# A change to a kernel

A Trainium2 kernel in raw Bass. Each change is traced through the code before it is run; then its result is given, and at the end why.

## The inputs

The reference program's inputs, by name, type and shape:

~~~text
x: float32 [16, 1024, 512]
ctx_1024: float32 [16, 64, 512]
fside_Bx16_0: float32 [16, 16]
L0_xattn_ln1_w: float32 [512]
L0_xattn_ln1_b: float32 [512]
L0_xattn_ln2_w: float32 [512]
L0_xattn_ln2_b: float32 [512]
L0_xattn_Wq: float32 [512, 1024]
L0_xattn_Wkv: float32 [512, 2048]
L0_xattn_Wout: float32 [1024, 512]
L0_ffn_weight: float32 [512, 512]
L0_ffn_aux_weight1: float32 [512, 512]
L0_ffn_aux_weight2: float32 [512, 512]
L0_ffn_bias: float32 [512]
~~~

## The kernel

This version passes the check below. Parts that the changes do not touch are left out, as marked.

~~~python
from contextlib import ExitStack
import numpy as np
import concourse.bass as bass
from concourse import mybir
F32 = mybir.dt.float32
F32R = mybir.dt.float32r
ALU = mybir.AluOpType
ACT = mybir.ActivationFunctionType
AX_X = mybir.AxisListType.X
P = 128
BANK = 512
EPS = 1e-5
B, ROWS, D = 16, 1024, 512
CTX, H, DH = 64, 16, 64
INNER = H * DH
PAIRS = H // 2
DC = D // P
TPB = ROWS // P
T = B * TPB
# ... lines 20 to 29 stand in the diff
            return ctx.enter_context(nc.sbuf_tensor(name, [P, cols], dt))
        def sem(name):
            return ctx.enter_context(nc.semaphore(name))
        M_hi, M_lo = sb("M_hi", DC * INNER, F32R), sb("M_lo", DC * INNER, F32R)
        N_hi, N_lo = sb("N_hi", PAIRS * D, F32R), sb("N_lo", PAIRS * D, F32R)
        Wq_hi, Wq_lo = sb("Wq_hi", PAIRS * D, F32R), sb("Wq_lo", PAIRS * D, F32R)
        Wo_hi, Wo_lo = sb("Wo_hi", PAIRS * D, F32R), sb("Wo_lo", PAIRS * D, F32R)
        W3_hi, W3_lo = sb("W3_hi", DC * D, F32R), sb("W3_lo", DC * D, F32R)
        bd = sb("bd", PAIRS * 2 * P, F32R)
        ku_hi, ku_lo = sb("ku_hi", PAIRS * CTX, F32R), sb("ku_lo", PAIRS * CTX, F32R)
        xT_hi, xT_lo = sb("xT_hi", D, F32R), sb("xT_lo", D, F32R)
        x2T_hi, x2T_lo = sb("x2T_hi", D, F32R), sb("x2T_lo", D, F32R)
        with nc.sbuf_tensor("stage_more", [P, 4 * D], F32) as stage_more:
            pass
        pT_hi, pT_lo = sb("pT_hi", INNER, F32R), sb("pT_lo", INNER, F32R)
        half_ones = [sb(f"half_ones{i}", P, F32R) for i in range(2)]
        ident = sb("ident", P)
        ffn_bias_row = sb("ffn_bias_row", D)
        fs = sb("fs", B * PAIRS)
        F_fac = sb("F_fac", B * PAIRS)
        U_fac = sb("U_fac", B * PAIRS)
# ... lines 51 to 58 stand in the diff
        row_sum = [sb(f"row_sum{i}", H) for i in range(2)]
        row_inv = [sb(f"row_inv{i}", H) for i in range(2)]
        area = sb("area", 15 * D)
        def carve():
            at = [0]
            def take(cols):
                at[0] += cols
                assert at[0] <= 15 * D
                return area[:, at[0] - cols:at[0]]
            return take
        take = carve()
        stage = [take(2 * D) for _ in range(3)]
        ctx_in = [take(D) for _ in range(3)]
        kv_out = [take(D) for _ in range(2)]
        ln1_w_row, ln1_b_row, ln2_w_row, ln2_b_row = (take(D) for _ in range(4))
# ... lines 74 to 89 stand in the diff
        def passes(eng, ps, pairs, wait_lo=None, last=True):
            n = 0
            for sh, _, mh, ml in pairs:
                for mv in (mh, ml):
                    mm = eng.matmul(ps, sh, mv, start=(n == 0), stop=False)
                    n += 1
            if wait_lo:
                wait_lo()
            for k, (_, sl, mh, _) in enumerate(pairs):
                mm = eng.matmul(ps, sl, mh, start=False, stop=(k == len(pairs) - 1))
            return mm
        RING_W = 5
        stage = stage + [stage_more[:, i * 2 * D:(i + 1) * 2 * D] for i in range(2)]
        wk_v = wkv.rearrange("(k p) (s n) -> s k p n", p=P, s=2)
        pairs_of = lambda w: w.rearrange("(g k p) n -> g p k n", p=P, k=2)
        A1, A2, W = pairs_of(aux1T), pairs_of(aux2), pairs_of(ffn_wT)
        WQ, WO = pairs_of(wqT), pairs_of(wout)
# ... lines 107 to 113 left out
        WQ_FIRST = len(chunks)
        chunks += [(WQ[g], Wq_hi, Wq_lo, g * 1024, "w3") for g in range(4)]
        chunks += [(WO[g], Wo_hi, Wo_lo, g * 1024, "k") for g in range(4)]
        CHUNKS = len(chunks)
        turn_bank, prod_ps = banks[0:4], banks[4:8]
        CTX_TILES = B * CTX // P
# ... lines 120 to 134 stand in the diff
            steps += [("kv", n)] + beside.get(n, [])
        kv_where = lambda n: (n // 16, (n // 8) % 2, n % 8)
# ... lines 137 to 142 stand in the diff
            "s_cbn", "s_cag", "s_cv", "s_crs", "s_cz", "s_czw", "s_czb"))
        s_a12, s_w3, s_turn = ([sem(f"{n}{w}") for w in ("", "_hi", "_lo")] for n in ("s_a12", "s_w3", "s_turn"))
        s_kv, s_kvo = sem("s_kv"), sem("s_kvo")
        s_kvst = [sem(f"s_kvst{i}") for i in range(2)]
        def evacuated(step, i):
            if step == "turn":
                cut = lambda y: y.rearrange("p (k r) -> p k r", k=DC)
                return [cut(y[:, :])[:, :, i * P:(i + 1) * P] for y in (N_hi, N_lo)] + [cut(turn_bank[i % 4][:])]
            hi, lo, col = (Wq_hi, Wq_lo, 2048) if step == "a12" else (W3_hi, W3_lo, 0)
            return [y[:, col + i * D:col + (i + 1) * D] for y in (hi, lo)] + [prod_ps[i][:]]
        sems_of = {"a12": s_a12, "w3": s_w3, "turn": s_turn}
        def setup_sp(sp):
            def load_chunk(c):
                at_least(sp, s_slo, c - RING_W + 1)
                dst, src = stage[c % RING_W], chunks[c][0]
                if len(src.shape) == 3:
                    dst = dst.rearrange("p (k n) -> p k n", k=2)
                sp.dma_start(dst, src).then_inc(s_stage[c % RING_W], 16)
            def load_row(row, dst, s):
                sp.dma_start(dst, row.rearrange("(a n) -> a n", a=1).to_broadcast([P, D])).then_inc(s, 16)
# ... lines 163 to 165 left out
            load_row(ln1_w, ln1_w_row, s_ln1)
            load_row(ln1_b, ln1_b_row, s_ln1)
            load_chunk(3)
            sp.dma_start(ident[:], ident_in).then_inc(s_ident, 16)
            for c in range(4, 10):
                load_chunk(c)
            load_row(ln2_w, ln2_w_row, s_rows)
            load_row(ln2_b, ln2_b_row, s_rows)
            load_row(ffn_bias, ffn_bias_row[:], s_rows)
            sp.dma_start(fs[:], fs_cols).then_inc(s_rows, 16)
            for c in range(10, 15):
                load_chunk(c)
            for step, i in steps:
                if step == "split" and 10 <= i and i + RING_W < CHUNKS:
                    load_chunk(i + RING_W)
                if step == "kv":
                    which, half, p = kv_where(i)
                    sp.wait_ge(s_kvo, i + 1)
                    sp.dma_start(kv_scratch[which, p, :, half * 8:half * 8 + 8, :],
                                 kv_out[i % 2].rearrange("p (b j) -> p b j", b=8)).then_inc(s_kvst[i % 2], 16)
                if step == "k0":
                    for q in s_kvst:
                        sp.wait_ge(q, 16 * 8)
                    sp.wait_ge(s_fold, 4)
                    load_k(sp, 0)
                if step == "x0":
# ... lines 192 to 199 stand in the diff
            ctx_t = ctx_rows.rearrange("(n p) d -> n p d", p=P)
            for i in range(3):
                pool.dma_start(ctx_in[i], ctx_t[i]).then_inc(s_ctx[i], 16)
            pool.wait_ge(s_const, 1)
            for step, i in steps:
                if step == "load":
                    pool.wait_ge(s_turn[0], i - 2)
                    pool.dma_start(ctx_in[i % 3], ctx_t[i]).then_inc(s_ctx[i % 3], 16)
                if step == "stats":
                    pool.wait_ge(s_cv, i + 1)
                    at_least(pool, s_cz, i)
                    pool.tensor_tensor(rs1[:], var1[:], minus_half[:], ALU.pow).then_inc(s_crs, 1)
                if step == "norm":
# ... lines 213 to 216 left out
                    pool.tensor_tensor(z, z, ln1_w_row, ALU.mult).then_inc(s_czw, 1)
                    pool.wait_ge(s_czw, i + 1)
                    pool.tensor_tensor(z, z, ln1_b_row, ALU.add).then_inc(s_czb, 1)
                if step == "k0":
                    pool.wait_ge(s_fac, 3)
                    k_prepare_pool(pool, 0)
                    ku_split_lo(pool, 0)
                if step == "x0":
                    pow1(pool, 0)
        def setup_act(act):
# ... lines 227 to 234 stand in the diff
                        act.wait_ge(s_w3[0], 4)
                    if gate == "k":
                        act.wait_ge(s_kv, 16)
                    act.copy(hi[:, col:col + 1024], stage[i % RING_W]).then_inc(s_shi, 1)
                if step in sems_of:
                    made, to_hi, _ = sems_of[step]
                    hi, _, ps = evacuated(step, i)
                    act.wait_ge(made, i + 1)
                    act.copy(hi, ps).then_inc(to_hi, 1)
                if step == "kv":
                    act.wait_ge(s_kv, i + 1)
                    at_least(act, s_kvst[i % 2], 16 * (i // 2))
                    act.copy(kv_out[i % 2], prod_ps[i % 4][:]).then_inc(s_kvo, 1)
                if step == "k0":
                    k_prepare_act(act, 0)
        def setup_dve(dve):
# ... lines 251 to 257 left out
            for step, i in steps:
                if step == "stats":
                    at_least(dve, s_cz, i)
                    dve.wait_ge(s_ctx[i % 3], 16 * (i // 3 + 1))
                    dve.bn_stats(bn1[:], ctx_in[i % 3]).then_inc(s_cbn, 1)
                    dve.wait_ge(s_cbn, i + 1)
                    dve.bn_aggr(mv1[:], bn1[:]).then_inc(s_cag, 1)
                    dve.wait_ge(s_cag, i + 1)
                    dve.tensor_scalar(var1[:], mv1[:, 1:2], EPS, None, ALU.add).then_inc(s_cv, 1)
                if step == "norm":
                    dve.wait_ge(s_crs, i + 1)
                    dve.tensor_scalar(ctx_in[i % 3], ctx_in[i % 3], mv1[:, 0:1], rs1[:, 0:1],
                                      ALU.subtract, ALU.mult).then_inc(s_cz, 1)
                if step == "split":
                    _, hi, lo, col, _ = chunks[i]
                    src = stage[i % RING_W]
                    dve.wait_ge(s_shi, i + 1)
                    dve.tensor_tensor(lo[:, col:col + 1024], src, hi[:, col:col + 1024].bitcast(F32),
                                      ALU.subtract).then_inc(s_slo, 1)
                if step in sems_of:
                    _, to_hi, to_lo = sems_of[step]
                    hi, lo, ps = evacuated(step, i)
                    dve.wait_ge(to_hi, i + 1)
                    dve.tensor_tensor(lo, ps, hi.bitcast(F32), ALU.subtract).then_inc(to_lo, 1)
                if step == "fold":
                    c = WQ_FIRST + i
                    src = stage[c % RING_W]
# ... lines 285 to 287 left out
                    dve.wait_ge(s_stage[c % RING_W], 16 * (c // RING_W + 1))
                    for k in range(2):
                        at_least(dve, s_bq, 2 * i + k)
                        dve.scalar_tensor_tensor(out=ctx_in[2], in0=src[:, k * D:(k + 1) * D], scalar=1.0,
                                                 in1=ln2_b_row, op0=ALU.mult, op1=ALU.mult,
                                                 accum_out=bq[:, 2 * i + k:2 * i + k + 1]).then_inc(s_bq, 1)
# ... lines 294 to 299 stand in the diff
                    v = lambda a: a[:].rearrange("p (b q) -> p b q", q=PAIRS)
                    dve.tensor_tensor(v(U_fac), v(F_fac), bq[:].unsqueeze(1).to_broadcast([P, B, PAIRS]),
                                      ALU.mult).then_inc(s_fac, 1)
                    dve.wait_ge(s_fac, 2)
                    dve.scalar_tensor_tensor(out=U_fac[:], in0=fs[:], scalar=SCALE, in1=U_fac[:],
                                             op0=ALU.mult, op1=ALU.add).then_inc(s_fac, 1)
                if step == "k0":
# ... lines 307 to 313 stand in the diff
                    ks = (2 * i, 2 * i + 1)
                    st = lambda y, k: y[:, k * D + m * P:k * D + (m + 1) * P]
                    mo = lambda y, k: y[:, k * D:(k + 1) * D]
                    pe.wait_ge(s_shi, 2 * i + 2)
                    for m in range(4):
# ... lines 319 to 327 left out
                if step == "w3":
# ... lines 329 to 331 left out
                    st = lambda y, k: y[:, 2048 + k * D + i * P:2048 + k * D + (i + 1) * P]
                    mo = lambda y, k: y[:, 2048 + k * D:2048 + (k + 1) * D]
                    passes(pe, prod_ps[i][:], [(st(M_hi, k), st(M_lo, k), mo(Wq_hi, k), mo(Wq_lo, k))
                                               for k in range(DC)]).then_inc(s_w3[0], 1)
                if step == "turn":
                    if i == 0:
                        pe.wait_ge(s_ident, 16)
                    at_least(pe, s_turn[2], i - 3)
                    pe.wait_ge(s_czb, i + 1)
                    for k in range(DC):
                        tr = pe.transpose(turn_bank[i % 4][:, k * P:(k + 1) * P], ctx_in[i % 3][:, k * P:(k + 1) * P], ident[:])
                    tr.then_inc(s_turn[0], 1)
                if step == "kv":
# ... lines 345 to 347 left out
                    if i == 16:
                        pe.wait_ge(s_slo, WQ_FIRST)
# ... lines 350 to 353 left out
                    else:
                        pe.wait_ge(s_kvo, i - 3)
                    w = (M_hi, M_lo) if which else (Wo_hi, Wo_lo)
                    st = lambda y, k: y[:, k * INNER + p * P:k * INNER + (p + 1) * P]
                    mo = lambda y, k: y[:, k * 1024 + half * BANK:k * 1024 + (half + 1) * BANK]
                    passes(pe, prod_ps[i % 4][:], [(st(w[0], k), st(w[1], k), mo(N_hi, k), mo(N_lo, k))
                                                   for k in range(DC)]).then_inc(s_kv, 1)
        two = lambda name: [sem(f"{name}{i}") for i in range(2)]
# ... lines 362 to 370 stand in the diff
        s_pT, s_pTh, s_pTl = two("s_pT"), two("s_pTh"), two("s_pTl")
        s_o, s_x2, s_f, s_fb, s_th, s_y = (sem(n) for n in ("s_o", "s_x2", "s_f", "s_fb", "s_th", "s_y"))
        s_m, s_mh, s_mr, s_mq, s_mlg, s_mlv = (sem(n) for n in ("s_m", "s_mh", "s_mr", "s_mq", "s_mlg", "s_mlv"))
        s_n, s_nh, s_nl = sem("s_n"), sem("s_nh"), sem("s_nl")
        s_bi, s_bs = two("s_bi"), sem("s_bs")
        s_ku, s_ks, s_kuh, s_kh, s_kp = (sem(n) for n in ("s_ku", "s_ks", "s_kuh", "s_kh", "s_kp"))
        s_kul = sem("s_kul")
        s_vh, s_vp = sem("s_vh"), sem("s_vp")
        heads = lambda a: a.rearrange("p (h j) -> p h j", j=CTX)
        half_of = lambda a, q: a[:, q * BANK:(q + 1) * BANK]
# ... lines 381 to 385 left out
            return bd[:, (2 * p + part) * P:(2 * p + part + n) * P]
        def dense(y, half):
            return y[half * DH:(half + 1) * DH, :].rearrange("p (q j) -> p q j", j=CTX)
        def of_batch(y, b):
            return y[:, bass.ds(b * PAIRS, PAIRS)].unsqueeze(2).to_broadcast([P, PAIRS, CTX])
# ... lines 391 to 396 stand in the diff
            src = kv_scratch[which].rearrange("q p b j -> b p q j")[bass.ds(b, 1)].rearrange("o p q j -> (o p) q j")
            sp.dma_start(kvf.rearrange("p (q j) -> p q j", j=CTX), src).then_inc(s, 16)
        def load_k(sp, b):
            at_least(sp, s_vp, b)
            load_kv(sp, 0, b, s_kin)
        def load_v(sp, b):
            sp.wait_ge(s_kp, b + 1)
            load_kv(sp, 1, b, s_vin)
        def k_prepare_pool(pool, b):
            pool.wait_ge(s_kin, 16 * b + 16)
            q = lambda a: a.rearrange("p (q j) -> p q j", j=CTX)
            pool.tensor_tensor(q(kus), q(kvf), of_batch(U_fac, b), ALU.mult).then_inc(s_ku, 1)
            pool.wait_ge(s_ku, b + 1)
            pool.tensor_tensor(q(kvf), q(kvf), of_batch(F_fac, b), ALU.mult).then_inc(s_ks, 1)
        def ku_split_lo(pool, b):
            pool.wait_ge(s_kuh, b + 1)
            pool.tensor_tensor(ku_lo[:], kus, ku_hi[:].bitcast(F32), ALU.subtract).then_inc(s_kul, 1)
        def diag_lo(dve, s_hi, s_done, b):
            dve.wait_ge(s_hi, b + 1)
            for half in range(2):
                last = dve.tensor_tensor(diag(1, half), dense(kvf, half), diag(0, half).bitcast(F32), ALU.subtract)
            last.then_inc(s_done, 1)
        def k_prepare_act(act, b):
            at_least(act, s_bi[1], b)
            act.wait_ge(s_ku, b + 1)
            act.copy(ku_hi[:], kus).then_inc(s_kuh, 1)
            at_least(act, s_n, 8 * b)
            act.wait_ge(s_ks, b + 1)
            for half in range(2):
                last = act.copy(diag(0, half), dense(kvf, half))
            last.then_inc(s_kh, 1)
        def v_prepare_act(act, b):
            act.wait_ge(s_vin, 16 * b + 16)
            act.wait_ge(s_m, 16 * b + 16)
            for half in range(2):
                last = act.copy(diag(0, half), dense(kvf, half))
# ... lines 433 to 447 left out
        def fold_m_pe(pe, b8, cs, free=lambda c: None):
            for c in cs:
# ... lines 450 to 456 left out
                for i in range(2):
                    p = 2 * g + i
                    st = lambda y: y[:, p * D + dc * P:p * D + (dc + 1) * P]
# ... lines 460 to 463 left out
        def bias_pe(pe, b8):
            pe.wait_ge(s_kul, b8 // 8 + 1)
            for half in range(2):
                pe.matmul(bias_ps[half][:], half_ones[half][:], ku_hi[:], start=True, stop=False)
                pe.matmul(bias_ps[half][:], half_ones[half][:], ku_lo[:], start=False, stop=True).then_inc(s_bi[half], 1)
        def m_act(act, b8, cs):
            for c in cs:
                act.wait_ge(s_m, 2 * b8 + c + 1)
                if c % 2 == 0:
# ... lines 473 to 475 left out
                    act.copy(in_pairs(m_cross[k % 2]), m_ps(c, 1)).then_inc(s_mq, 1)
                act.copy(m_part(M_hi, c), m_ps(c, 0)).then_inc(s_mh, 1)
        def m_dve(dve, b8, cs):
            for c in cs:
# ... lines 480 to 486 left out
                dve.tensor_tensor(rest, m_ps(c, 0), m_part(M_hi, c, F32), ALU.subtract).then_inc(s_mr, 1)
                if c % 2:
                    dve.wait_ge(s_mr, 2 * b8 + c + 1)
                    dve.tensor_tensor(m_part(M_lo, c), m_ps(c, 1), rest, ALU.add).then_inc(s_mlv, 1)
        def m_pool(pool, b8, ks):
            for k in ks:
                pool.wait_ge(s_mr, 2 * b8 + 2 * k + 1)
                pool.wait_ge(s_mq, b8 + k + 1)
                pool.tensor_tensor(m_part(M_lo, 2 * k), in_pairs(m_rest_g[k % 2]), in_pairs(m_cross[k % 2]),
                                   ALU.add).then_inc(s_mlg, 1)
        def fold_n_pe(pe, b8, ps, free):
            pe.wait_ge(s_vp, b8 // 8 + 1)
            for p in ps:
# ... lines 500 to 503 left out
                mo = lambda y: y[:, p * D:(p + 1) * D]
                passes(pe, fold_ps[p % 4][:], [(bd_cols(p, 0), bd_cols(p, 1), mo(Wo_hi), mo(Wo_lo))]).then_inc(s_n, 1)
        def fold_hi(act, b8, cs, produced, done, dst):
            for c in cs:
                act.wait_ge(produced, b8 + c + 1)
                act.copy(dst(c), fold_ps[c % 4][:]).then_inc(done, 1)
        def fold_lo(dve, b8, cs, produced, done, hi, lo):
            for c in cs:
                dve.wait_ge(produced, b8 + c + 1)
                dve.tensor_tensor(lo(c), fold_ps[c % 4][:], hi(c).bitcast(F32), ALU.subtract).then_inc(done, 1)
        def bias_copy(dve, b8):
            for half in range(2):
                dve.wait_ge(s_bi[half], b8 // 8 + 1)
                last = dve.tensor_copy(bias.rearrange("p (q s j) -> p q s j", s=2, j=CTX)[:, :, half, :],
                                       bias_ps[half][:].rearrange("p (q j) -> p q j", j=CTX))
            last.then_inc(s_bs, 1)
        n_cols = lambda y, c: y[:, c * D:(c + 1) * D]
        N_fold = (s_nh, s_nl, lambda c: n_cols(N_hi, c), lambda c: n_cols(N_lo, c))
        def layernorm_stats(dve, src, bn, mv, var, s_bn_, s_ag_, s_var_, u, mul, add, between=None):
            dve.bn_stats(bn[:], src).then_inc(s_bn_, 1)
            dve.wait_ge(s_bn_, u + 1)
            if between:
                between()
            dve.bn_aggr(mv[:], bn[:]).then_inc(s_ag_, 1)
            dve.wait_ge(s_ag_, u + 1)
            dve.tensor_scalar(var[:], mv[:, 1:2], mul, add, ALU.mult, ALU.add).then_inc(s_var_, 1)
        def turn(pe, ps, src, s):
            for k in range(4):
                tr = pe.transpose(ps[:, k * P:(k + 1) * P], src[:, k * P:(k + 1) * P], ident[:])
            tr.then_inc(s, 1)
        def ln1_stats(dve, u, r, between=None):
# ... lines 535 to 559 stand in the diff
                        attn=not known or 1 <= t <= T, chain=not known or t >= 2,
                        fold_m=m == 7 and (not known or t + 1 < T), fold_n=m == 0 and (not known or t < T),
                        more=not known or t + TPB < T)
        def ended(t, m):
            back = [2]
            if isinstance(t, int):
                back = [] if t < 2 or t == T else [2] if t < T else [3, 2]
            return [(t - k, (m - k) % RING) for k in back]
        def slot_sp(sp, t, m):
            has = parts(t, m)
            if has["more"] and m == 2:
                load_k(sp, (t + 6) // 8)
            if has["chain"]:
                sp.wait_ge(s_y, t - 1)
# ... lines 574 to 579 stand in the diff
        def slot_pe(pe, t, m):
            has = parts(t, m)
            first = isinstance(t, int) and t == 0
            attn_first = isinstance(t, int) and t == T
            if has["scores"]:
                pe.wait_ge(s_xTh, t + 1)
                for q in range(2):
                    if m == 0:
                        pe.wait_ge(s_mlg, t + 4 * q + 4)
                        pe.wait_ge(s_mlv, t + 4 * q + 4)
                        m_bank_read(pe, t, 12 + q)
                    if m == 1:
                        pe.wait_ge(s_nl, t + 4 + q)
                    at_least(pe, s_sb[q], t)
                    mo = lambda y, k: y[:, k * INNER + q * BANK:k * INNER + (q + 1) * BANK]
# ... lines 595 to 604 stand in the diff
                st = lambda y, k: y[:, k * P:(k + 1) * P]
                mo = lambda y, k: y[:, k * D:(k + 1) * D]
                def before_lo():
                    if has["fold_m"]:
                        fold_m_pe(pe, t + 1, (0, 1), lambda c: pe.wait_ge(s_sb[c], t + 1))
                    pe.wait_ge(s_x2Tl, t - 1)
# ... lines 611 to 617 stand in the diff
            if has["attn"]:
                if m == 1:
                    pe.wait_ge(s_nl, t + 7)
                for q in range(2):
                    pe.wait_ge(s_p[q], t)
                    at_least(pe, s_pTl[q], t - 1)
                    turn(pe, pT_ps[q], half_of(S[(m - 1) % 2], q), s_pT[q])
            if has["chain"] and not attn_first:
                chain()
            if has["attn"]:
# ... lines 628 to 634 stand in the diff
                              lambda c: pe.wait_ge(s_pTl[c - 2], t))
                    if quarter == 0:
                        pe.wait_ge(s_bs, t // 8 + 1)
                if has["attn"]:
                    q, ks = quarter // 2, (2 * quarter, 2 * quarter + 1)
                    pe.wait_ge(s_pTh[q], t)
                    for k in ks:
                        for mv in (N_hi, N_lo):
                            pe.matmul(O_ps[:], pT_hi[:, k * P:(k + 1) * P], n_cols(mv, k),
                                      start=(k == 0 and mv is N_hi), stop=False)
                    pe.wait_ge(s_pTl[q], t)
                    for k in ks:
# ... lines 647 to 658 stand in the diff
            first = isinstance(t, int) and t == 0
            attn_first = isinstance(t, int) and t == T
            def exp(q):
                act.wait_ge(s_sub[q], t + 1)
                s = half_of(S[m % 2], q)
                act.activation(s, s, ACT.Exp).then_inc(s_ex[q], 1)
            def x2T_hi_part():
                act.wait_ge(s_x2T, t - 1)
                at_least(act, s_f, t - 2)
                act.copy(x2T_hi[:], x2T_ps[:]).then_inc(s_x2Th, 1)
            if has["chain"] and not attn_first:
                x2T_hi_part()
            if has["attn"]:
                at_least(act, s_o, t - 1)
                for q in range(2):
                    act.wait_ge(s_pT[q], t)
                    act.copy(half_of(pT_hi, q), pT_ps[q][:]).then_inc(s_pTh[q], 1)
            if has["chain"] and attn_first:
                x2T_hi_part()
            if has["scores"]:
                exp(0)
                if first:
                    fold_hi(act, t, range(4), s_n, s_nh, N_fold[2])
                exp(1)
            if has["fold_n"] and not first:
                v_prepare_act(act, t // 8)
            if has["more"] and m == 4:
                k_prepare_act(act, (t + 4) // 8)
            if has["fold_m"]:
                m_act(act, t + 1, range(10))
            for u, _ in ended(t, m):
                act.wait_ge(s_fb, u + 1)
                act.activation(hid, hid, ACT.Tanh).then_inc(s_th, 1)
# ... lines 692 to 698 stand in the diff
                fold_hi(act, t, range(4 * first, 8), s_n, s_nh, N_fold[2])
        def slot_dve(dve, t, m):
            has = parts(t, m)
            first = isinstance(t, int) and t == 0
            r2 = (m - 2) % RING
            attn_first = isinstance(t, int) and t == T
            def x2T_lo_part():
                dve.wait_ge(s_x2Th, t - 1)
                at_least(dve, s_f, t - 2)
                dve.tensor_tensor(x2T_lo[:], x2T_ps[:], x2T_hi[:].bitcast(F32), ALU.subtract).then_inc(s_x2Tl, 1)
            def pT_lo_part():
                at_least(dve, s_o, t - 1)
                for q in range(2):
                    dve.wait_ge(s_pTh[q], t)
                    dve.tensor_tensor(half_of(pT_lo, q), pT_ps[q][:], half_of(pT_hi, q).bitcast(F32),
                                      ALU.subtract).then_inc(s_pTl[q], 1)
# ... lines 715 to 728 stand in the diff
                                  ALU.max).then_inc(s_mx[q], 1)
            if has["chain"]:
                dve.wait_ge(s_o, t - 1)
                dve.tensor_tensor(xr[r2], O_ps[:], xr[r2], ALU.add).then_inc(s_x2, 1)
                if attn_first:
                    pT_lo_part()
                dve.wait_ge(s_x2, t - 1)
                layernorm_stats(dve, xr[r2], bn2, mv2, var2, s_bn2, s_ag2, s_var2, t - 2, 1.0, EPS,
                                (lambda: read_scores(0)) if has["scores"] else None)
            elif has["scores"]:
# ... lines 739 to 748 stand in the diff
                read_scores(1)
            for u, _ in ended(t, m)[:-1]:
                add_bias(u)
            if has["chain"] and not attn_first:
# ... lines 753 to 763 stand in the diff
                x2T_lo_part()
            if has["fold_n"] and not first:
# ... lines 766 to 772 stand in the diff
                m_dve(dve, t + 1, range(2))
            if has["scores"]:
                for q in range(2):
                    hs = slice(q * H2, (q + 1) * H2)
                    dve.wait_ge(s_ex[q], t + 1)
                    dve.tensor_reduce(row_sum[m % 2][:, hs], heads(half_of(S[m % 2], q)), AX_X, ALU.add).then_inc(s_sum[q], 1)
                    if has["fold_m"]:
                        m_dve(dve, t + 1, range(2 + 2 * q, 4 + 2 * q))
                    dve.wait_ge(s_sum[q], t + 1)
                    dve.reciprocal(row_inv[m % 2][:, hs], row_sum[m % 2][:, hs]).then_inc(s_inv[q], 1)
            for u, _ in ended(t, m)[-1:]:
                add_bias(u)
            if has["more"] and m == 4:
                diag_lo(dve, s_kh, s_kp, (t + 4) // 8)
# ... lines 787 to 793 stand in the diff
                fold_lo(dve, t, range(8), *N_fold)
        def slot_pool(pool, t, m):
            has = parts(t, m)
            def by_head(q, row, op, s_wait, s_done):
                s = heads(half_of(S[m % 2], q))
                pool.wait_ge(s_wait[q], t + 1)
                pool.tensor_tensor(s, s, row[m % 2][:, q * H2:(q + 1) * H2].unsqueeze(2).to_broadcast([P, H2, CTX]),
# ... lines 801 to 807 stand in the diff
            if has["following"]:
                pow1(pool, t + 1)
            if has["scores"]:
                by_head(1, row_max, ALU.subtract, s_mx, s_sub)
            if has["fold_m"]:
                m_pool(pool, t + 1, range(1))
            if has["scores"]:
                by_head(0, row_inv, ALU.mult, s_inv, s_p)
            if has["fold_m"]:
                m_pool(pool, t + 1, range(1, 3))
            if has["scores"]:
                by_head(1, row_inv, ALU.mult, s_inv, s_p)
            if has["fold_m"]:
                m_pool(pool, t + 1, range(3, 5))
            for u, r2 in ended(t, m):
                pool.wait_ge(s_th, u + 1)
                pool.tensor_tensor(xr[r2], xr[r2], hid, ALU.add).then_inc(s_y, 1)
            if has["fold_m"]:
# ... lines 826 to 830 left out
        def run(eng, slot):
# ... lines 832 to 836 left out
            for t in range(T - 6, T + 2):
                slot(eng, t, t % TPB)
        with nc.Block() as block:
            @block.sync
            def _(sp):
                setup_sp(sp)
                run(sp, slot_sp)
                for r in range(RING):
                    sp.wait_ge(s_xout[r], 16 * (T // RING))
# ... lines 846 to 870 stand in the diff
                run(dve, slot_dve)
            @block.gpsimd
            def _(pool):
                setup_pool(pool)
                m_pool(pool, 0, range(8))
                run(pool, slot_pool)
def kernel(x, ctx_1024, fside_Bx16_0, L0_xattn_ln1_w, L0_xattn_ln1_b, L0_xattn_ln2_w, L0_xattn_ln2_b,
           L0_xattn_Wq, L0_xattn_Wkv, L0_xattn_Wout, L0_ffn_weight, L0_ffn_aux_weight1, L0_ffn_aux_weight2,
           L0_ffn_bias):
    import concourse.bacc as bacc
    from concourse.bass_utils import run_bass_kernel_spmd
    fs_cols = np.ascontiguousarray(
        np.repeat(np.asarray(fside_Bx16_0).reshape(B, PAIRS, 2).transpose(2, 0, 1).reshape(2, 1, B * PAIRS), P // 2, axis=1)
# ... lines 884 to 889 stand in the diff
        "ln2_w": np.ascontiguousarray(L0_xattn_ln2_w), "ln2_b": np.ascontiguousarray(L0_xattn_ln2_b),
        "wqT": np.ascontiguousarray(np.asarray(L0_xattn_Wq).T),
        "wkv": np.ascontiguousarray(L0_xattn_Wkv), "wout": np.ascontiguousarray(L0_xattn_Wout),
        "ffn_wT": np.ascontiguousarray(np.asarray(L0_ffn_weight).T),
        "aux1T": np.ascontiguousarray(np.asarray(L0_ffn_aux_weight1).T),
        "aux2": np.ascontiguousarray(L0_ffn_aux_weight2),
        "ffn_bias": np.ascontiguousarray(L0_ffn_bias),
        "ident_in": np.eye(P, dtype=np.float32),
# ... lines 898 to 901 left out
    out = nc.dram_tensor("y_dram", (B, ROWS, D), F32, kind="ExternalOutput").ap()
    build(nc, *args, out)
    r = run_bass_kernel_spmd(nc, [{f"{name}_dram": a for name, a in arrays.items()}], core_ids=[0])
    return r.results[0]["y_dram"]
~~~

## The check

Each version is built for the chip and then run in the instruction-level simulator with its race detector on. The run must end, and the outputs must be finite and agree with the reference within bounds. A version can fail by a data race, a semaphore race, a deadlock, NaN or inf, wrong values, a read of memory that it has not written, or a refusal by the build. The simulator fills memory that was never written with NaN and refuses most reads of bytes that still belong to an earlier tile.

## Change 1, to the kernel above

~~~diff
--- before.py
+++ after.py
@@ -20,10 +20,11 @@
 RING = 4
 SCALE = DH ** -0.5
 assert DH == CTX == P // 2 and D == BANK and INNER == 2 * BANK and TPB == 8 and TPB % RING == 0
-def build(nc, x, ctx_rows, fs_cols, ln1_w, ln1_b, ln2_w, ln2_b, wqT, wkv, wout, ffn_wT, aux1T, aux2,
+def build(nc, x, x_turned, ctx_rows, fs_cols, ln1_w, ln1_b, ln2_w, ln2_b, wqT, wkv, wout, ffn_wT, aux1T, aux2,
           ffn_bias, ident_in, out):
     kv_scratch = nc.dram_tensor("kv_scratch", (2, PAIRS, P, B, CTX), F32, kind="Internal").ap()
     x_t = x.rearrange("b (n p) d -> (b n) p d", p=P)
+    xT_t = x_turned
     out_t = out.rearrange("b (n p) d -> (b n) p d", p=P)
     with ExitStack() as ctx:
         def sb(name, cols, dt=F32):
@@ -51,8 +52,8 @@
         bq = sb("bq", PAIRS)
         minus_half = sb("minus_half", 1)
         zero_col = sb("zero_col", 1)
-        bn1, bn2 = sb("bn1", 6), sb("bn2", 6)
-        mv1, mv2 = sb("mv1", 2), sb("mv2", 2)
+        bn1, bn2, bn_w = sb("bn1", 6), sb("bn2", 6), sb("bn_w", 6)
+        mv1, mv2, mv_w = sb("mv1", 2), sb("mv2", 2), sb("mv_w", 2)
         var1, var2 = sb("var1", 1), sb("var2", 1)
         rs1, rs2 = sb("rs1", 1), sb("rs2", 1)
         row_max = [sb(f"row_max{i}", H) for i in range(2)]
@@ -74,16 +75,17 @@
         take = carve()
         xr = [take(D) for _ in range(RING)]
         S = [take(INNER) for _ in range(2)]
-        xn, x2n, hid = take(D), take(D), take(D)
+        xT = [take(D) for _ in range(2)]
+        hid = take(D)
         bias = take(INNER)
         kvf, kus = take(PAIRS * CTX), take(PAIRS * CTX)
         m_rest_v, m_cross, m_rest_g = ([y[:, i * 2 * P:(i + 1) * 2 * P] for i in range(2)]
                                        for y in (kus, S[0][:, 0:BANK], S[0][:, BANK:INNER]))
         banks = [ctx.enter_context(nc.psum_tensor(f"bank{i}", [P, BANK], F32)) for i in range(8)]
         S_ps, pT_ps = banks[0:2], banks[2:4]
-        xT_ps, x2T_ps, O_ps, F_ps = banks[4:8]
+        spare_ps, x2T_ps, O_ps, F_ps = banks[4:8]
         fold_ps = S_ps + pT_ps
-        bias_ps = (O_ps, xT_ps)
+        bias_ps = (O_ps, spare_ps)
         def at_least(eng, s, n):
             if not isinstance(n, int) or n > 0:
                 eng.wait_ge(s, n)
@@ -120,15 +122,15 @@
         pe_steps = [("mix", 0), ("mix", 1), ("turn", 0), ("turn", 1), ("w3", 0), ("w3", 1), ("turn", 2),
                     ("w3", 2), ("turn", 3), ("w3", 3)]
         steps = [("split", 0), ("split", 1), ("stats", 0), ("norm", 0), ("split", 2), ("split", 3), ("stats", 1),
-                 ("norm", 1), ("split", 4), ("split", 5), ("a12", 0), ("a12", 1), ("stats", 2), ("a12", 2), ("a12", 3),
+                 ("norm", 1), ("center", 4), ("split", 4), ("center", 5), ("split", 5), ("a12", 0), ("a12", 1), ("stats", 2), ("a12", 2), ("a12", 3),
                  ("turn", 0), ("load", 3), ("norm", 2), ("turn", 1), ("load", 4), ("split", 6), ("split", 7),
                  ("stats", 3), ("norm", 3), ("w3", 0), ("split", 8), ("stats", 4), ("w3", 1), ("norm", 4), ("split", 9),
                  ("turn", 2), ("load", 5),
                  ("w3", 2), ("turn", 3), ("load", 6), ("w3", 3), ("stats", 5), ("norm", 5)]
         beside = {0: [("turn", 4), ("load", 7), ("stats", 6), ("norm", 6)], 1: [("split", 10)], 2: [("stats", 7), ("norm", 7), ("split", 11)],
                   3: [("turn", 5)], 4: [("split", 12)], 5: [("turn", 6)], 6: [("turn", 7)],
-                  7: [("split", 13), ("fold", 0)], 15: [("factors", 0)], 22: [("k0", 0)], 27: [("x0", 0)]}
-        beside |= {8 + 2 * g: [("split", WQ_FIRST + g)] + [("fold", g + 1)] * (g < 3) for g in range(4)}
+                  7: [("split", 13), ("fold", 0), ("center", 14)], 15: [("factors", 0)], 22: [("k0", 0)], 27: [("x0", 0)]}
+        beside |= {8 + 2 * g: [("split", WQ_FIRST + g)] + [("fold", g + 1), ("center", WQ_FIRST + g + 1)] * (g < 3) for g in range(4)}
         beside |= {17 + g: [("split", WQ_FIRST + 4 + g)] for g in range(4)}
         for n in range(4 * PAIRS):
             pe_steps += [("kv", n)] + {0: [("turn", 4)], 2: [("turn", 5)], 4: [("turn", 6)], 5: [("turn", 7)]}.get(n, [])
@@ -137,6 +139,8 @@
         s_const, s_ones, s_ident, s_ln1, s_rows = (sem(n) for n in ("s_const", "s_ones", "s_ident", "s_ln1", "s_rows"))
         s_stage = [sem(f"s_stage{i}") for i in range(RING_W)]
         s_ctx = [sem(f"s_ctx{i}") for i in range(3)]
+        CENTERED = {c: n for n, c in enumerate((4, 5, *range(WQ_FIRST, WQ_FIRST + 4)))}
+        s_wbn, s_wag, s_wc = sem("s_wbn"), sem("s_wag"), sem("s_wc")
         s_bq, s_fold, s_fac = sem("s_bq"), sem("s_fold"), sem("s_fac")
         s_shi, s_slo = sem("s_shi"), sem("s_slo")
         s_cbn, s_cag, s_cv, s_crs, s_cz, s_czw, s_czb = (sem(n) for n in (
@@ -192,8 +196,11 @@
                     sp.wait_ge(s_slo, CHUNKS)
                     load_x(sp, 0, 0)
                     load_x(sp, 1, 1)
+                    sp.wait_ge(s_bq, 2 * 4)
+                    load_xT(sp, 0, 0)
             for q in s_kvst:
                 sp.wait_ge(q, 16 * 16)
+            load_xT(sp, 1, 1)
             load_v(sp, 0)
         def setup_pool(pool):
             pool.memset(minus_half[:], -0.5).then_inc(s_const, 1)
@@ -227,8 +234,8 @@
             for step, i in steps:
                 if step == "split":
                     _, hi, _, col, gate = chunks[i]
-                    if WQ_FIRST <= i < WQ_FIRST + 4:
-                        act.wait_ge(s_fold, i - WQ_FIRST + 1)
+                    if i in CENTERED:
+                        act.wait_ge(s_wc, 2 * CENTERED[i] + 2)
                     else:
                         act.wait_ge(s_stage[i % RING_W], 16 * (i // RING_W + 1))
                     if gate == "w3":
@@ -294,6 +301,19 @@
                     dve.wait_ge(s_bq, 2 * i + 2)
                     v = src.rearrange("p (k n) -> p k n", k=2)
                     dve.tensor_tensor(v, v, ln2_w_row.unsqueeze(1).to_broadcast([P, 2, D]), ALU.mult).then_inc(s_fold, 1)
+                if step == "center":
+                    dve.wait_ge(s_stage[i % RING_W], 16 * (i // RING_W + 1))
+                    if i >= WQ_FIRST:
+                        dve.wait_ge(s_fold, i - WQ_FIRST + 1)
+                    for k in range(2):
+                        n = 2 * CENTERED[i] + k
+                        row = stage[i % RING_W][:, k * D:(k + 1) * D]
+                        at_least(dve, s_wc, n)
+                        dve.bn_stats(bn_w[:], row).then_inc(s_wbn, 1)
+                        dve.wait_ge(s_wbn, n + 1)
+                        dve.bn_aggr(mv_w[:], bn_w[:]).then_inc(s_wag, 1)
+                        dve.wait_ge(s_wag, n + 1)
+                        dve.tensor_scalar(row, row, mv_w[:, 0:1], None, ALU.subtract).then_inc(s_wc, 1)
                 if step == "factors":
                     dve.tensor_scalar(F_fac[:], fs[:], SCALE, SCALE, ALU.mult, ALU.add).then_inc(s_fac, 1)
                     dve.wait_ge(s_fac, 1)
@@ -307,7 +327,6 @@
                     diag_lo(dve, s_kh, s_kp, 0)
                 if step == "x0":
                     ln1_stats(dve, 0, 0)
-                    ln1_apply(dve, 0, 0)
         def setup_pe(pe):
             for step, i in pe_steps:
                 if step == "mix":
@@ -362,9 +381,10 @@
         s_xin = [sem(f"s_xin{i}") for i in range(RING)]
         s_xout = [sem(f"s_xout{i}") for i in range(RING)]
         s_kin, s_vin = sem("s_kin"), sem("s_vin")
-        s_bn1, s_ag1, s_var1, s_rs1, s_xn = (sem(n) for n in ("s_bn1", "s_ag1", "s_var1", "s_rs1", "s_xn"))
-        s_bn2, s_ag2, s_var2, s_rs2, s_x2n = (sem(n) for n in ("s_bn2", "s_ag2", "s_var2", "s_rs2", "s_x2n"))
-        s_xT, s_xTh, s_xTl = sem("s_xT"), sem("s_xTh"), sem("s_xTl")
+        s_bn1, s_ag1, s_var1, s_rs1 = (sem(n) for n in ("s_bn1", "s_ag1", "s_var1", "s_rs1"))
+        s_bn2, s_ag2, s_var2, s_rs2 = (sem(n) for n in ("s_bn2", "s_ag2", "s_var2", "s_rs2"))
+        s_xT = two("s_xT")
+        s_xTh, s_xTl = sem("s_xTh"), sem("s_xTl")
         s_x2T, s_x2Th, s_x2Tl = sem("s_x2T"), sem("s_x2Th"), sem("s_x2Tl")
         s_sc, s_sb, s_mx, s_sub, s_ex = two("s_sc"), two("s_sb"), two("s_mx"), two("s_sub"), two("s_ex")
         s_sum, s_inv, s_p = two("s_sum"), two("s_inv"), two("s_p")
@@ -391,6 +411,9 @@
         def load_x(sp, u, r):
             at_least(sp, s_xout[r], 4 * (u - r) if not isinstance(u, int) else 16 * (u // RING))
             sp.dma_start(xr[r], x_t[bass.ds(u, 1), :, :].rearrange("o p d -> (o p) d")).then_inc(s_xin[r], 16)
+        def load_xT(sp, u, r):
+            at_least(sp, s_xTl, u - 1)
+            sp.dma_start(xT[r], xT_t[bass.ds(u, 1), :, :].rearrange("o p c -> (o p) c")).then_inc(s_xT[r], 16)
         def x_loaded(eng, u, r):
             eng.wait_ge(s_xin[r], 4 * (u - r) + 16)
         def load_kv(sp, which, b, s):
@@ -535,25 +558,18 @@
             x_loaded(dve, u, r)
             layernorm_stats(dve, xr[r], bn1, mv1, var1, s_bn1, s_ag1, s_var1, u, 1.0 + EPS,
                             EPS * EPS, between)
-        def ln1_apply(dve, u, r):
-            dve.wait_ge(s_rs1, u + 1)
-            at_least(dve, s_xT, u)
-            dve.tensor_scalar(xn, xr[r], mv1[:, 0:1], rs1[:, 0:1], ALU.subtract, ALU.mult).then_inc(s_xn, 1)
         def pow1(pool, u):
             pool.wait_ge(s_var1, u + 1)
-            at_least(pool, s_xn, u)
+            at_least(pool, s_sb[1], u)
             pool.tensor_tensor(rs1[:], var1[:], minus_half[:], ALU.pow).then_inc(s_rs1, 1)
-        def turn_xn(pe, u):
-            pe.wait_ge(s_xn, u + 1)
-            turn(pe, xT_ps, xn, s_xT)
-        def xT_split_hi(act, u):
-            act.wait_ge(s_xT, u + 1)
+        def xT_split_hi(act, u, r):
+            act.wait_ge(s_xT[r], 8 * (u - r) + 16)
             at_least(act, s_sc[1], u)
-            act.copy(xT_hi[:], xT_ps[:]).then_inc(s_xTh, 1)
-        def xT_split_lo(dve, u):
+            act.copy(xT_hi[:], xT[r]).then_inc(s_xTh, 1)
+        def xT_split_lo(dve, u, r):
             dve.wait_ge(s_xTh, u + 1)
             at_least(dve, s_sc[1], u)
-            dve.tensor_tensor(xT_lo[:], xT_ps[:], xT_hi[:].bitcast(F32), ALU.subtract).then_inc(s_xTl, 1)
+            dve.tensor_tensor(xT_lo[:], xT[r], xT_hi[:].bitcast(F32), ALU.subtract).then_inc(s_xTl, 1)
         def parts(t, m):
             known = isinstance(t, int)
             return dict(scores=not known or t < T, following=not known or t + 1 < T,
@@ -574,6 +590,7 @@
                 r = (m - 2) % RING
                 sp.dma_start(out_t[bass.ds(t - 2, 1), :, :].rearrange("o p d -> (o p) d"), xr[r]).then_inc(s_xout[r], 16)
             if not isinstance(t, int) or t + 2 < T:
+                load_xT(sp, t + 2, m % 2)
                 load_x(sp, t + 2, (m + 2) % RING)
             if has["more"] and m == 5:
                 load_v(sp, (t + 3) // 8)
@@ -595,10 +612,10 @@
                     st = lambda y, k: y[:, k * P:(k + 1) * P]
                     passes(pe, S_ps[q][:], [(st(xT_hi, k), st(xT_lo, k), mo(M_hi, k), mo(M_lo, k)) for k in range(DC)],
                            (lambda: pe.wait_ge(s_xTl, t + 1)) if q == 0 else None).then_inc(s_sc[q], 1)
-            def turn_x2n():
-                pe.wait_ge(s_x2n, t - 1)
+            def turn_x2():
+                pe.wait_ge(s_x2, t - 1)
                 at_least(pe, s_x2Tl, t - 2)
-                turn(pe, x2T_ps, x2n, s_x2T)
+                turn(pe, x2T_ps, xr[(m - 2) % RING], s_x2T)
             def chain():
                 pe.wait_ge(s_x2Th, t - 1)
                 at_least(pe, s_fb, t - 2)
@@ -611,7 +628,7 @@
                 passes(pe, F_ps[:], [(st(x2T_hi, k), st(x2T_lo, k), mo(W3_hi, k), mo(W3_lo, k)) for k in range(DC)],
                        before_lo).then_inc(s_f, 1)
             if has["chain"] and not attn_first:
-                turn_x2n()
+                turn_x2()
             if has["fold_m"]:
                 pe.wait_ge(s_x2, t - 1)
                 bias_pe(pe, t + 1)
@@ -628,7 +645,6 @@
                 at_least(pe, s_x2, t - 1)
             if first:
                 fold_n_pe(pe, t, range(4), lambda c: pe.wait_ge(s_sb[c], t + 1) if c < 2 else None)
-                turn_xn(pe, t + 1)
             for quarter in range(4):
                 if has["fold_m"]:
                     fold_m_pe(pe, t + 1, ((2, 3, 4), (5, 6, 7), (8, 9, 10, 11), (12, 13, 14, 15))[quarter],
@@ -647,12 +663,10 @@
                         mm = pe.matmul(O_ps[:], pT_lo[:, k * P:(k + 1) * P], n_cols(N_hi, k), start=False, stop=(k == 7))
                     if quarter == 3:
                         mm.then_inc(s_o, 1)
-                if quarter == (2 if has["fold_m"] else 1) and has["following"] and not first:
-                    turn_xn(pe, t + 1)
             if has["fold_n"]:
                 fold_n_pe(pe, t, range(4 * first, 8), lambda c: pe.wait_ge(s_sb[c], t + 1) if c < 2 else None)
             if has["chain"] and attn_first:
-                turn_x2n()
+                turn_x2()
                 chain()
         def slot_act(act, t, m):
             has = parts(t, m)
@@ -692,7 +706,7 @@
             if has["fold_m"]:
                 m_act(act, t + 1, range(10, 12))
             if has["following"]:
-                xT_split_hi(act, t + 1)
+                xT_split_hi(act, t + 1, (m + 1) % 2)
             if has["fold_m"]:
                 m_act(act, t + 1, range(12, 16))
             if has["fold_n"]:
@@ -715,14 +729,18 @@
             def add_bias(u):
                 dve.wait_ge(s_f, u + 1)
                 at_least(dve, s_y, u)
-                dve.tensor_tensor(hid, F_ps[:], ffn_bias_row[:], ALU.add).then_inc(s_fb, 1)
+                dve.wait_ge(s_rs2, u + 1)
+                dve.scalar_tensor_tensor(out=hid, in0=F_ps[:], scalar=rs2[:, 0:1], in1=ffn_bias_row[:],
+                                         op0=ALU.mult, op1=ALU.add).then_inc(s_fb, 1)
             def read_scores(q):
                 dve.wait_ge(s_sc[q], t + 1)
                 at_least(dve, s_pT[q], t - 1)
                 if m == 0 and q == 0:
                     dve.wait_ge(s_bs, t // 8 + 1)
                     dve.wait_ge(s_mlg, t + 8)
-                dve.tensor_tensor(half_of(S[m % 2], q), S_ps[q][:], half_of(bias, q), ALU.add).then_inc(s_sb[q], 1)
+                dve.wait_ge(s_rs1, t + 1)
+                dve.scalar_tensor_tensor(out=half_of(S[m % 2], q), in0=S_ps[q][:], scalar=rs1[:, 0:1],
+                                         in1=half_of(bias, q), op0=ALU.mult, op1=ALU.add).then_inc(s_sb[q], 1)
             def maximum(q):
                 dve.wait_ge(s_sb[q], t + 1)
                 dve.tensor_reduce(row_max[m % 2][:, q * H2:(q + 1) * H2], heads(half_of(S[m % 2], q)), AX_X,
@@ -739,10 +757,6 @@
                 read_scores(0)
             if has["scores"]:
                 maximum(0)
-            if has["chain"]:
-                dve.wait_ge(s_rs2, t - 1)
-                at_least(dve, s_x2T, t - 2)
-                dve.tensor_scalar(x2n, xr[r2], mv2[:, 0:1], rs2[:, 0:1], ALU.subtract, ALU.mult).then_inc(s_x2n, 1)
             if has["following"]:
                 ln1_stats(dve, t + 1, (m + 1) % RING, lambda: read_scores(1))
             elif has["scores"]:
@@ -753,11 +767,8 @@
                 x2T_lo_part()
             if first:
                 fold_lo(dve, t, range(2), *N_fold)
-                ln1_apply(dve, t + 1, (m + 1) % RING)
             if has["scores"]:
                 maximum(1)
-            if has["following"] and not first:
-                ln1_apply(dve, t + 1, (m + 1) % RING)
             if has["attn"] and not attn_first:
                 pT_lo_part()
             if has["chain"] and attn_first:
@@ -766,7 +777,7 @@
                 diag_lo(dve, s_vh, s_vp, t // 8)
             if has["fold_n"] and first:
                 fold_lo(dve, t, range(2, 4), *N_fold)
-                xT_split_lo(dve, t + 1)
+                xT_split_lo(dve, t + 1, (m + 1) % 2)
                 fold_lo(dve, t, range(4, 8), *N_fold)
             if has["fold_m"]:
                 bias_copy(dve, t + 1)
@@ -787,7 +798,7 @@
             if has["fold_m"]:
                 m_dve(dve, t + 1, range(6, 12))
             if has["following"] and not first:
-                xT_split_lo(dve, t + 1)
+                xT_split_lo(dve, t + 1, (m + 1) % 2)
             if has["fold_m"]:
                 m_dve(dve, t + 1, range(12, 16))
             if has["fold_n"] and not first:
@@ -801,7 +812,7 @@
                                    op).then_inc(s_done[q], 1)
             if has["chain"]:
                 pool.wait_ge(s_var2, t - 1)
-                at_least(pool, s_x2n, t - 2)
+                at_least(pool, s_fb, t - 2)
                 pool.tensor_tensor(rs2[:], var2[:], minus_half[:], ALU.pow).then_inc(s_rs2, 1)
             if has["scores"]:
                 by_head(0, row_max, ALU.subtract, s_mx, s_sub)
@@ -846,25 +857,22 @@
             @block.tensor
             def _(pe):
                 setup_pe(pe)
-                pe.wait_ge(s_kvo, 4 * PAIRS - 3)
-                turn_xn(pe, 0)
                 pe.wait_ge(s_slo, CHUNKS)
                 fold_m_pe(pe, 0, range(16))
                 pe.wait_ge(s_kvo, 4 * PAIRS)
-                pe.wait_ge(s_xTl, 1)
                 bias_pe(pe, 0)
                 run(pe, slot_pe)
             @block.scalar
             def _(act):
                 setup_act(act)
-                xT_split_hi(act, 0)
+                xT_split_hi(act, 0, 0)
                 m_act(act, 0, range(16))
                 v_prepare_act(act, 0)
                 run(act, slot_act)
             @block.vector
             def _(dve):
                 setup_dve(dve)
-                xT_split_lo(dve, 0)
+                xT_split_lo(dve, 0, 0)
                 m_dve(dve, 0, range(16))
                 bias_copy(dve, 0)
                 diag_lo(dve, s_vh, s_vp, 0)
@@ -884,6 +892,7 @@
         .reshape(P, B * PAIRS))
     arrays = {
         "x": np.ascontiguousarray(x),
+        "x_turned": np.ascontiguousarray(np.asarray(x).reshape(T, P, DC, P).transpose(0, 3, 2, 1).reshape(T, P, D)),
         "ctx_rows": np.ascontiguousarray(np.asarray(ctx_1024).reshape(B * CTX, D)),
         "fs_cols": fs_cols,
         "ln1_w": np.ascontiguousarray(L0_xattn_ln1_w), "ln1_b": np.ascontiguousarray(L0_xattn_ln1_b),
~~~

### Trace

1. Inventory of the hunks, in order.
   - `build` gains `x_turned` / `xT_t`; `bn_w`, `mv_w` are added (8 fp32 columns).
   - In `area`, `xT[0..1]` replace `xn`, `x2n`; bank 4 becomes `spare_ps`.
   - "center" steps are added for chunks 4, 5 and WQ_FIRST..+3, with `CENTERED`, `s_wbn`, `s_wag`, `s_wc`. ACT split waits on `s_wc`.
   - `load_xT` and two `s_xT` semaphores are added. `ln1_apply`, `turn_xn`, `s_xn`, `s_x2n` go.
   - `pow1` waits on `s_sb[1]`; the `rs2` pow waits on `s_fb`.
   - `turn_x2` transposes raw `xr`. `read_scores` and `add_bias` apply `rs1`, `rs2`.
   - The DVE block that waited on `s_rs2` and wrote `x2n` is removed. Setup calls and host arrays follow.

2. Area layout. Setup takes stage 0..6D, `ctx_in` 6D..9D, `kv_out` 9D..11D, rows 11D..15D. The loop takes `xr` 0..4D, `S` 4D..8D, `xT[0]` 8D..9D, `xT[1]` 9D..10D, `hid` 10D..11D. Does `load_xT(sp, 0, 0)` overwrite live `ctx_in[2]`? Its last DVE user is the fold scratch `out=ctx_in[2]`, and SP waits `s_bq >= 8`, all eight increments. Earlier transposes precede kv 16, reached through gate "k" and `s_slo >= CHUNKS`. `xT[1]` lies on `kv_out[0]`, and `load_xT(sp, 1, 1)` follows `s_kvst >= 256` on both. Closed.

3. xT recycling. In slot t, `load_xT(sp, t + 2, m % 2)` waits `s_xTl >= t+1`, which the split of tile t raised in slot t-1; that split waited on `s_xTh`, so both readers are done. The ACT threshold is `8 * (u - r) + 16`: u=0 gives 16, u=2 gives 32, u=3, r=1 gives 32. One DMA per semaphore is in flight. The Trainium skill's DMA page requires the full count, which this is. The host layout, [T, c, k·128+r], matches the old transposed bank. Closed.

4. Center. Operation n waits `s_wc >= n` before reusing `bn_w`, then `s_wbn >= n+1`, then `s_wag >= n+1`, then writes `row` in place. Chunk order is 4, 5, 14.., giving n = 0..11 if WQ_FIRST is 14, as ("split", 13) followed by ("center", 14) suggests. ACT waits `2 * CENTERED[i] + 2`: 2, 4, 6, and so on. For WQ chunks, centering waits `s_fold`, after bq and the scaling. Step order puts center(14) after fold(0) and before split(14). No deadlock; the stage refill still waits `s_slo`. Centering removes the mean along d, the axis contracted later, so the mean subtraction is legitimately folded if chunks 4 and 5 are the W chunks. The line naming them is left out, but `mix` takes chunks 0..3. Closed on the printed lines.

5. rs1. `read_scores(q)` waits `s_rs1 >= t+1`. Pool writes rs1 for t+1 after `s_sb[1] >= t+1`, the last reader of tile t's rs1, and DVE executes the half-0 reader earlier with a wait on the same queue before it. Could the new `var1` be written before Pool read the old one? DVE in slot t has passed `s_rs1 >= t+1` in `read_scores(0)` before `ln1_stats(t+1)` writes `var1`. Closed by that wait.

6. Operands. `scalar_tensor_tensor` takes one PSUM tensor, one SBUF tensor and an SBUF [P, 1] scalar, all fp32 from partition 0. The PSUM page allows one PSUM tensor input on VectorE, so this is legal.

7. xr and banks. `turn_x2` reads `xr[r2]` after `s_x2 >= t-1`. Pool's later `xr += hid` waits `s_th`, behind `s_fb`, `s_f`, `x2T_hi` and `s_x2T`: ordered. `spare_ps` is written by `bias_pe` only, after `s_kvo >= 32` in setup. Closed.

8. rs2 itself. Pool in slot t writes rs2 for u = t-2 after `s_fb >= t-2`, that is after `add_bias(t-3)`. `add_bias(u)` waits `s_rs2 >= u+1`. In slot T+1, `ended` is [T-2, T-1]: DVE's `add_bias(T-2)` raises `s_fb` to T-1, Pool then forms rs2 for T-1, ACT and Pool finish y for T-2, then `add_bias(T-1)` runs. No cycle.

9. var2, the operand of that pow. DVE writes it in `layernorm_stats` for u = t-2; Pool reads it in `pool.tensor_tensor(rs2[:], var2[:], minus_half[:], ALU.pow).then_inc(s_rs2, 1)`. What holds back the next DVE write of var2? The removed block had `dve.wait_ge(s_rs2, t - 1)` in every chain slot. Its only replacement is `dve.wait_ge(s_rs2, u + 1)` inside `add_bias`.
   - Middle slot t = 50: `ended` gives u = 48, so `add_bias(48)` waits `s_rs2 >= 49` before slot 51 writes var2. Ordered.
   - t = T-1 = 127: u = 125, `s_rs2 >= 126`. Ordered.
   - t = T = 128: `back = [] if t < 2 or t == T`, so no `add_bias` runs. But `chain` is true, and DVE writes var2 for u = 126 (`s_var2` = 127) and Pool reads it, raising `s_rs2` to 127.
   - t = 129: DVE runs `layernorm_stats` for u = 127, writing var2 again, before `add_bias(126)` with its wait `s_rs2 >= 127`.

10. Is that pair ordered by another route? Before the slot 129 write, DVE waits `s_o >= 128`, then its own `s_x2`, `s_bn2`, `s_ag2`. In slot 128, DVE also waits `s_pTh`, `s_x2Th`, `s_o >= 127`.
    - `s_o` = 128 comes from PE in slot 128, whose inputs are `s_p >= 128` (Pool's slot 127 `by_head`, before the pow in queue order), `s_x2 >= 127`, `s_pTh` and `s_pTl`.
    - ACT's slot 128 work waits `s_pT`, `s_x2T`, `s_o` and `s_f >= 126`.
    - Pool's slot 128 has no scores, no fold and an empty `ended`, so its pow is the only Pool instruction there, and its sole increment, `s_rs2`, is waited on only in `add_bias(126)`.
    - These last slots are unrolled by `for t in range(T - 6, T + 2)`, with no barrier between them.
   Nothing orders Pool's read of var2 in slot 128 before DVE's overwrite in slot 129. The read normally comes much earlier in time, but that is only timing.

11. Remaining places. `mv2` and `bn2` are now DVE-only. `x2T_ps` is rewritten after `s_x2Tl >= t-2`. Setup's `xT_split_hi(act, 0, 0)` waits `s_xT[0] >= 16`. No further fault appears.

12. Weighing. Numerics, space, operands and progress all hold on the printed lines. The one fault is the write-after-read on `var2` across slots T and T+1, left by the removed `s_rs2` wait, since `add_bias` is skipped in slot T. A detector that judges by semaphore ordering should report it near the end of the run; one that judged only by observed time might not. The forecast is a data race.

Verdict before the run: it fails with a data race (chance of passing: 12 in 100).

### Result

The version failed with a data race.

~~~text
RaceCondition: Single-core race (core 0)
WRITE(var2) without proper synchronization with prior op READ(var2) which is Pool instruction #1107, but this WRITE is only synchronized with Pool instructions through #1105.
Prior Instruction I-5238 :  PL TensorTensor wait:S[s_fb]>=126 out=[dt.float32@rs2_set:[[1, 128], [1, 1]]] in=[dt.float32@var2_set:[[1, 128], [1, 1]], dt.float32@minus_half_set:[[1, 128], [1, 1]]] op=AluOpType.pow  update:S[s_rs2]++1
Current Instruction I-4772 : DVE TensorScalarPtr wait:S[s_ag2]>=128 out=[dt.float32@var2_set:[[1, 128], [1, 1]]] in=[dt.float32@mv2_set+1:[[2, 128], [1, 1]], 1, 0.00001] op0=AluOpType.mult reverse0=False op1=AluOpType.add reverse1=False apply_transpose=False is_tensor_scalar_addr=False is_scalar_tensor_tensor=False is_tensor_tensor_scan=False negate_second_output=False  update:S[s_var2]++1
~~~

## Trying a fix

Steps 9 and 10 found this: I-5238 on Pool (`s_fb` >= 126) reads `var2` in slot 128, and I-4772 on DVE (`s_ag2` >= 128) overwrites it in slot 129. DVE must first wait for `s_rs2` >= 127, which is `t - 2` when t = 129.

~~~diff
--- before.py
+++ after.py
@@ -752,4 +752,5 @@
                     pT_lo_part()
                 dve.wait_ge(s_x2, t - 1)
+                at_least(dve, s_rs2, t - 2)
                 layernorm_stats(dve, xr[r2], bn2, mv2, var2, s_bn2, s_ag2, s_var2, t - 2, 1.0, EPS,
                                 (lambda: read_scores(0)) if has["scores"] else None)
~~~

The pow that raises `s_rs2` to `t - 2` is the last reader of the old `var2`, so the overwrite now follows it. In slot 129 that pow needs only `s_fb` >= 126 and `s_var2` >= 127, both raised before the new wait, so no cycle forms. Up to slot 128 `add_bias` already implies the wait. The remaining risk is a hidden fault in slot 129 or wrong values from centering; both look unlikely. Chance of passing: 88 in 100.

The patched version passed the check.

The run confirms that the new wait closes the reported pair and that nothing further fails in this check; the patched version was not run on a chip. It cures the fault and keeps the whole change. In slot 129 the wait stands ahead of `bn_stats`, so `bn_stats` and `bn_aggr`, which do not touch `var2`, also wait for the slot 128 pow. `var1` needs no such mend.

## Why change 1 failed

Engines are ordered only by semaphores, as the Trainium skill's architecture page says, so each overwrite of a single-buffered value must be ordered after its readers on other engines, by a wait on their counts or through a chain of other waits. Before the change, `dve.wait_ge(s_rs2, t - 1)` in the `x2n` block gave that order in every chain slot, slot 128 included. A chip has the same unordered pair: a late Pool would form tile 126's `rs2` from tile 127's variance. How often that happens is not run.

The trace in hindsight. The forecast was right. Step 9 decided it, by following `s_rs2` through t = 50, 127, 128 and 129 and finding that slot 128 runs no `add_bias`. Step 10 ruled out the other routes, including `s_o >= 128`.

Step 4 rests on left-out lines for what chunks 4 and 5 hold and for WQ_FIRST being 14. The patched version's pass settles its doubt for the simulator, since the centering is outside the repair. The second doubt in step 12, that a detector judging by observed time might miss the pair, is settled: the detector reported the pair.

To carry over. When a removed block held a cross-engine wait, list the values that the wait protected from overwrite, and check that some wait or chain of waits still orders each read before the next overwrite in every slot, including those where a helper such as `ended` returns nothing.
